# A change to a kernel

A Trainium2 kernel in raw Bass. Each change is traced through the code before it is run; then its result is given, and at the end why.

## The inputs

The reference program's inputs, by name, type and shape:

~~~text
L0_attn_hidden_states: float32 [8, 256, 512]
L0_attn_w_in: float32 [1284, 512]
L0_attn_conv_w: float32 [768, 4]
L0_attn_conv_b: float32 [768]
L0_attn_A_log: float32 [4]
L0_attn_D: float32 [4]
L0_attn_dt_bias: float32 [4]
L0_attn_w_out: float32 [512, 512]
L0_attn_ln1_w: float32 [512]
L0_attn_ln2_w: float32 [512]
L0_attn_gate_w: float32 [1792, 512]
L0_attn_up_w: float32 [1792, 512]
L0_attn_down_w: float32 [512, 1792]
L0_ffn_w1: float32 [1376, 512]
L0_ffn_w3: float32 [1376, 512]
L0_ffn_w2: float32 [512, 1376]
L0_ffn_lora_A1: float32 [16, 512]
L0_ffn_lora_B1: float32 [1376, 16]
L0_ffn_lora_A3: float32 [16, 512]
L0_ffn_lora_B3: float32 [1376, 16]
L0_ffn_lora_A2: float32 [16, 1376]
L0_ffn_lora_B2: float32 [512, 16]
L1_attn_w_qkv: float32 [512, 768]
L1_attn_w_o: float32 [512, 512]
L1_ffn_qweight: int32 [8, 512, 16]
L1_ffn_lut4: float32 [512, 16]
L1_ffn_lut8: float32 [512, 256]
L1_ffn_bias: float32 [512]
~~~

## The kernel

This version passes the check below. Parts that the changes do not touch are left out, as marked.

~~~python
from contextlib import ExitStack, nullcontext
import numpy as np
import concourse.bass as bass
from concourse import mybir
P = 128
BATCH, SEQ, DIM = 8, 256, 512
TOK = BATCH * SEQ
NT = TOK // P
BT = 512
TPB = BT // P
NB = TOK // BT
DT = DIM // P
HEADS = 4
# ... lines 14 to 19 left out
AH, AKV, HD = 32, 8, 16
REP = AH // AKV
QKV = (AH + 2 * AKV) * HD
# ... lines 23 to 27 left out
AX = mybir.AxisListType.X
C_ID, C_TRI, C_MT, C_MN = 0, P, 2 * P, 3 * P
C_COS = 4 * P
# ... lines 31 to 41 stand in the diff
    nc.clear_and_free_semaphores(Signal.live)
    Signal.live.clear()
    nc.all_engine_barrier()
class Recurring:
    def __init__(self, nc):
        self.nc, self.signals = nc, {}
    def sig(self, name, per, turns):
        if name not in self.signals:
# ... lines 50 to 56 stand in the diff
    def __init__(self, nc, ctx):
        self.nc, self.ctx = nc, ctx
    def sb(self, name, shape, dt=F32):
# ... lines 60 to 67 stand in the diff
def f(ap):
    return ap.bitcast(F32)
def product(pe, out, w_hi, w_lo, x_hi, x_lo, first, last):
    pe.matmul(out, w_hi, x_hi, start=first, stop=False)
    pe.matmul(out, w_hi, x_lo, start=False, stop=False)
    return pe.matmul(out, w_lo, x_hi, start=False, stop=last)
def split_weights(nc, tag, dram, chunks, slots, w_hi, w_lo, scale=1.0):
    SLOTS = slots
    assert chunks % SLOTS == 0
    with ExitStack() as ctx:
        m = Memory(nc, ctx)
        raw = m.sb(f"{tag}_raw", [P, SLOTS, 512])
        loaded = [m.sig(f"{tag}_loaded{s}", 16) for s in range(SLOTS)]
        hi_done = m.sig(f"{tag}_hi", SLOTS)
        lo_done = m.sig(f"{tag}_lo", SLOTS)
        block = ctx.enter_context(nc.Block())
        @block.sync
        def _(sp):
            with sp.Fori(0, chunks // SLOTS) as i:
                for s in range(SLOTS):
                    sp.wait_ge(*lo_done.at(i, 0))
                    sp.dma_start(raw[:, s, :], dram[:, bass.ds(i * SLOTS + s, 1), :]).then_inc(loaded[s].sem, 16)
        @block.scalar
        def _(act):
            with act.Fori(0, chunks // SLOTS) as i:
                for s in range(SLOTS):
                    act.wait_ge(*loaded[s].at(i, 16))
                    act.activation(w_hi[:, bass.ds(i * SLOTS + s, 1), :], raw[:, s:s + 1, :], ACT.Copy, scale=scale)\
                       .then_inc(hi_done.sem, 1)
        @block.vector
        def _(dve):
            with dve.Fori(0, chunks // SLOTS) as i:
                for s in range(SLOTS):
                    dve.wait_ge(*hi_done.at(i, s + 1))
                    dve.scalar_tensor_tensor(w_lo[:, bass.ds(i * SLOTS + s, 1), :], raw[:, s:s + 1, :], scale,
                                             f(w_hi[:, bass.ds(i * SLOTS + s, 1), :]), ALU.mult, ALU.subtract)\
                       .then_inc(lo_done.sem, 1)
def mixer(nc, d, consts, stream):
    X_, B_, C_, Z_ = 0, 1, 2, 6
    NPROJ, NCONV = 10, 6
    with ExitStack() as ctx:
        m = Memory(nc, ctx)
        w_hi = m.sb("a_w_hi", [P, 14, 512], F32R)
        w_lo = m.sb("a_w_lo", [P, 14, 512], F32R)
# ... lines 112 to 162 left out
        ps = m.banks("a_ps")
        TR, RING, SMALL, CSB, SC, YB = 0, 2, 4, 5, 6, 7
        dt_ps, cs_ps = ps[:, SMALL, 0:16], ps[:, SMALL, 16:32]
        sig = m.sig
# ... lines 167 to 190 left out
        ident, tri, mask_t = consts[:, C_ID:C_ID + P], consts[:, C_TRI:C_TRI + P], consts[:, C_MT:C_MT + P]
        sel = vecs[0:HEADS, 82 + DIM:VEC_COLS]
        SIDE = [4, 5, 9, 10]
        roots = sig("a_roots"); c_sum = sig("a_c_sum", 2)
        def side_free(eng, i, c):
            if c % 2:
                eng.wait_ge(*st_mm.at(i, c // 2 + 1))
            else:
                eng.wait_ge(*y_mm.at(i, c))
        block = ctx.enter_context(nc.Block())
        @block.sync
        def _(sp):
            sp.dma_start(vecs[:, :], d["vecs"]).then_inc(vecs_in.sem, 16)
            xv = d["x"].rearrange("(t p) n -> p t n", p=P)
            with sp.Fori(0, NB) as i:
                sp.wait_ge(*h_tp.at(i, 0))
                sp.dma_start(xt[:, :, :], xv[:, bass.ds(i * TPB, TPB), :]).then_inc(x_in.sem, 16)
        @block.gpsimd
        def _(pool):
            pool.memset(minus_half[:, :], -0.5).then_inc(setup.sem, 1)
            pool.wait_ge(*setup.at(0, 3))
            with pool.Fori(0, NB) as i:
# ... lines 213 to 225 left out
                for n in range(5):
                    src = bT[:, :] if n == 0 else acc[:, (n + 1) % 2, :, :].rearrange("p a b -> p (a b)")
                    hi = bT_hi[:, :] if n == 0 else cT_hi[:, n - 1, :]
                    lo = bT_lo[:, :] if n == 0 else cT_lo[:, n - 1, :]
                    pool.wait_ge(*bc_hi.at(i, n + 1))
                    pool.wait_ge(*y_mm.at(i, 0))
                    pool.tensor_tensor(lo, src, f(hi), ALU.subtract).then_inc(bc_lo.sem, 1)
# ... lines 233 to 465 left out
        def _(pe):
            pe.wait_ge(*setup.at(0, 3))
            with pe.Fori(0, NB) as i:
# ... lines 469 to 484 left out
                def project(n):
# ... lines 486 to 489 left out
                    for k in range(DT):
                        mm = product(pe, ps[:, RING + n % 2, :], w_hi[:, n, k * P:(k + 1) * P],
# ... lines 492 to 494 left out
                def decays(c):
# ... lines 496 to 500 left out
                    for h in range(HEADS):
                        mm = pe.matmul(ps[:, CSB, h * P:(h + 1) * P], sel[0:HEADS, h * P:(h + 1) * P],
# ... lines 503 to 519 left out
                def values(c):
# ... lines 521 to 524 left out
                    mm = product(pe, ps[:, YB, :].rearrange("p (a b) -> p a b", a=HEADS), xk_hi[:, c, :],
                                 xk_lo[:, c, :], att_hi[:, :, :], att_lo[:, :, :], True, not odd)
                    if odd:
                        pe.wait_ge(*stl.at(i, c // 2 + 1))
                        pe.wait_ge(*sidel.at(i, c + 1))
                        for h in range(HEADS):
                            mm = product(pe, ps[:, YB, h * P:(h + 1) * P], st_hi[:, h, :], st_lo[:, h, :],
                                         side_hi[:, h, :], side_lo[:, h, :], False, h == HEADS - 1)
                    mm.then_inc(y_mm.sem, 1)
                def output(c):
# ... lines 535 to 539 left out
                    for h in range(HEADS):
                        mm = product(pe, ps[:, RING + c % 2, :], y_hi[:, h, :], y_lo[:, h, :],
# ... lines 542 to 549 left out
                for c in range(TPB):
                    tp = pe.transpose(ps[0:HEADS, TR, c * P:(c + 1) * P], csv[:, c * HEADS:(c + 1) * HEADS], ident)
# ... lines 552 to 555 left out
                for c in range(TPB):
                    tp = pe.transpose(ps[:, TR + 1, c * P:(c + 1) * P], xT[:, c * P:(c + 1) * P], ident)
# ... lines 558 to 560 left out
                for q in range(2):
                    tp = pe.transpose(ps[:, TR, q * P:(q + 1) * P], bT[:, 2 * q * P:(2 * q + 1) * P], ident)
# ... lines 563 to 589 left out
FIRST, LAST = (0, 4), (3, 6)
def fold_lora(nc, d, consts, folded):
# ... lines 592 to 594 left out
    with ExitStack() as ctx:
        m = Memory(nc, ctx)
        lora = m.sb("f_raw", [K, AC + BC])
        parts = m.sb("f_parts", [K, AC + BC], F32R)
        raw = m.sb("f_w", [P, 2, UNIT])
# ... lines 600 to 606 stand in the diff
        def _(sp):
            sp.dma_start(lora[:, :], d["lora"]).then_inc(lora_in.sem, 16)
            for j in range(NU_C):
                if j >= 2:
                    sp.wait_ge(*w_out[j % 2].at(j // 2, 0))
                sp.dma_start(raw[:, j % 2, :], d["w_mlp"][:, NU_B + j, :]).then_inc(w_in[j % 2].sem, 16)
        @block.gpsimd
        def _(pool):
            for j in range(NU_C):
                pool.wait_ge(*added.at(0, j + 1))
                pool.dma_start(folded[:, j, :], raw[:, j % 2, :]).then_inc(w_out[j % 2].sem, 16)
            for u in range(2):
                pool.wait_ge(*w_out[u].at((NU_C + 1 - u) // 2, 0))
        @block.scalar
        def _(act):
            act.wait_ge(*lora_in.at(0, 16))
            act.activation(parts[:, :], lora[:, :], ACT.Copy).then_inc(hi.sem, 1)
        @block.vector
        def _(dve):
            dve.wait_ge(*hi.at(0, 1))
            for rows, cols in ((slice(64, 96), slice(0, AC)), (slice(32, 64), slice(AC, AC + BC))):
                dve.tensor_tensor(parts[rows, cols], lora[rows, cols], f(parts[rows, cols]), ALU.subtract)\
                   .then_inc(lo.sem, 1)
            for j in range(NU_C):
                dve.wait_ge(*ba.at(0, j + 1))
                dve.wait_ge(*w_in[j % 2].at(j // 2, 16))
                b = 3 * (j % 2)
                dve.scalar_tensor_tensor(raw[:, j % 2, :], ps[:, b:b + 3, :].rearrange("p a b -> p (a b)"), 2.0,
                                         raw[:, j % 2, :], ALU.mult, ALU.add).then_inc(added.sem, 1)
        @block.tensor
        def _(pe):
            pe.wait_ge(*lo.at(0, 2))
            for j in range(NU_C):
                if j >= 2:
                    pe.wait_ge(*added.at(0, j - 1))
                b = 3 * (j % 2)
                for g in range(2):
                    for k in range(DT):
                        pe.matmul(ps[:, b + g, k * P:(k + 1) * P], parts[:, g * DIM + k * P:g * DIM + (k + 1) * P],
                                  parts[:, AC + g * NU_C * P + j * P:AC + g * NU_C * P + (j + 1) * P],
                                  start=True, stop=True)
                pe.matmul(ps[:, b + 2, :], parts[:, 2 * DIM + j * P:2 * DIM + (j + 1) * P],
                          parts[:, AC + BC - DIM:AC + BC], start=True, stop=True).then_inc(ba.sem, 1)
def mlp_group(nc, recurring, g, weights, nxt, nxt_dram, hT_hi, hT_lo, work, consts, stream, x_dram, x_store, ln2):
    first, last, residual = g in FIRST, g in LAST, g < 4
    units = GROUPS[g][1]
    w_hi, w_lo = weights
    raw, sil, prod, a_hi, a_lo, tok, small, ps = work
    stats, mv, rs = small
    G, U, ACC = 0, 2, 4
    ident = consts[:, C_ID:C_ID + P]
    with ExitStack() as ctx:
        m = Memory(nc, ctx)
        sig = recurring.sig
        gate_up, silu, prodd = (sig("m_" + n, units, NB) for n in ("gate_up", "silu", "prod"))
        hi, lo, down = (sig("m_" + n, units, NB) for n in ("hi", "lo", "down"))
        summed = sig("m_summed", 4, NB)
        w_in, wh, wl = (sig("m_w_" + n, p, NB if nxt else 0) for n, p in (("in", 16), ("hi", 1), ("lo", 1)))
        norms = NB if first or last else 0
        bn, agg, rstep, root = (sig("m_" + n, p, norms) for n, p in (("bn", 4), ("agg", 4), ("rstep", 3), ("root", 1)))
        hf, tp, fh, fl = (sig("m_" + n, 4, NB if first else 0) for n in ("hf", "tp", "fh", "fl"))
        x_in, scaled, x_sum = (sig("m_" + n, p, NB if last else 0) for n, p in (("x_in", 64), ("scaled", 4), ("x_sum", 4)))
        stored = sig("m_stored", 16, NB if last and x_store is not None else 0)
        const = sig("m_const", 1, 1)
        part = nxt and nxt[0].shape[1] // NB
        block = ctx.enter_context(nc.Block())
        def tiles(i, c):
            return stream[:, bass.ds(i * TPB + c, 1), :]
        def sweep(eng, body, ahead):
            if first:
                ahead(0)
                with eng.Fori(0, NB - 1) as i:
# ... lines 679 to 686 left out
        def _(sp):
            def body(i, feeds):
                if nxt:
                    sp.wait_ge(*wl.at(i, 0))
                    sp.dma_start(raw[:, 0:part], nxt_dram[:, bass.ds(i * part, part)]).then_inc(w_in.sem, 16)
                if last:
                    for c in range(TPB):
                        wait_apart(sp, *(x_sum.at(i, c - 1) if c >= 2 else x_sum.at(i, 0)))
                        if c:
                            sp.wait_ge(*x_in.at(i, 16 * c))
                        sp.dma_start(tok[:, c % 2:c % 2 + 1, :], x_dram[:, bass.ds(i * TPB + c, 1), :])\
                          .then_inc(x_in.sem, 16)
                if last and x_store is not None:
                    wait_apart(sp, *x_sum.at(i, 4))
                    sp.wait_ge(*stored.at(i, 0))
                    sp.dma_start(x_store[:, bass.ds(i * TPB, TPB), :], stream[:, bass.ds(i * TPB, TPB), :])\
                      .then_inc(stored.sem, 16)
            with sp.Fori(0, NB) as i:
                body(i, False)
            if last and x_store is not None:
                sp.wait_ge(*stored.at(NB, 0))
# ... lines 708 to 735 left out
        def _(act):
# ... lines 737 to 758 left out
            def ahead(i):
# ... lines 760 to 825 left out
        def _(pe):
            def feed_half(i, half, ahead):
# ... lines 828 to 831 left out
                for c in (2 * half, 2 * half + 1):
                    pe.wait_ge(*hf.at(i, c + 1))
                    for k in range(DT):
                        mm = pe.transpose(ps[:, (G, U)[c % 2], k * P:(k + 1) * P], tok[:, c % 2, k * P:(k + 1) * P],
                                          ident)
                    mm.then_inc(tp.sem, 1)
            def body(i, feeds):
                cols = bass.ds(i * BT, BT)
                def gu(j):
# ... lines 841 to 849 left out
                    for bank, at in ((G + s, 0), (U + s, 512)):
                        for k in range(DT):
                            col = slice(j * UNIT + at + k * P, j * UNIT + at + (k + 1) * P)
                            mm = product(pe, ps[:, bank, :], w_hi[:, col], w_lo[:, col], hT_hi[:, k, cols],
                                         hT_lo[:, k, cols], k == 0, k == DT - 1)
                    mm.then_inc(gate_up.sem, 1)
                def dn(j):
# ... lines 857 to 860 left out
                    for c in range(TPB):
                        rows = slice(c * P, (c + 1) * P)
                        mm = product(pe, ps[:, ACC + c, :], a_hi[:, j % 2, rows], a_lo[:, j % 2, rows],
# ... lines 864 to 878 left out
            def ahead(i):
# ... lines 880 to 882 left out
def mlps(nc, d, consts, stream, folded, x1_store):
    with ExitStack() as ctx:
        m = Memory(nc, ctx)
        sets = [[m.sb(f"m_w{s}_{p}", [P, n * UNIT], F32R) for p in ("hi", "lo")] for s, n in ((0, 4), (1, 3))]
# ... lines 887 to 896 left out
        ps = m.banks("m_ps")
        recurring = Recurring(nc)
        tiled = lambda ap: ap.rearrange("(t p) n -> p t n", p=P)
        def group_weights(g):
            u, n = GROUPS[g]
            src = d["w_mlp"] if u < NU_B else folded
            u = u if u < NU_B else u - NU_B
            return src[:, u:u + n, :].rearrange("p a b -> p (a b)")
        with ExitStack() as c2:
            m2 = Memory(nc, c2)
            loaded, hi, lo, ln_in = m2.sig("m0_in", 16), m2.sig("m0_hi"), m2.sig("m0_lo"), m2.sig("m0_ln")
            block = c2.enter_context(nc.Block())
            src = group_weights(0)
            @block.sync
            def _(sp):
                sp.dma_start(ln2[:, :], d["ln2"]).then_inc(ln_in.sem, 16)
                with sp.Fori(0, 4) as i:
                    sp.wait_ge(*lo.at(i, 0))
                    sp.dma_start(raw[:, :], src[:, bass.ds(i * UNIT, UNIT)]).then_inc(loaded.sem, 16)
                sp.wait_ge(*ln_in.at(0, 16))
            @block.scalar
            def _(act):
                with act.Fori(0, 4) as i:
                    act.wait_ge(*loaded.at(i, 16))
                    act.activation(sets[0][0][:, bass.ds(i * UNIT, UNIT)], raw[:, :], ACT.Copy).then_inc(hi.sem, 1)
            @block.vector
            def _(dve):
                with dve.Fori(0, 4) as i:
                    dve.wait_ge(*hi.at(i, 1))
                    cols = bass.ds(i * UNIT, UNIT)
                    dve.tensor_tensor(sets[0][1][:, cols], raw[:, :], f(sets[0][0][:, cols]), ALU.subtract)\
                       .then_inc(lo.sem, 1)
        work = (raw, sil, prod, a_hi, a_lo, tok, small, ps)
        for g in range(len(GROUPS)):
            nxt = sets[(g + 1) % 2] if g + 1 < len(GROUPS) else None
            mlp_group(nc, recurring, g, sets[g % 2], nxt, nxt and group_weights(g + 1), hT_hi, hT_lo, work, consts, stream,
                      tiled(d["x"]) if g < 4 else tiled(x1_store), tiled(x1_store) if g == 3 else None, ln2[:, :])
def attention_inputs(nc, d, consts, stream, qkv):
    QK = (AH + AKV) * HD
    with ExitStack() as ctx:
        m = Memory(nc, ctx)
        w_hi = m.sb("q_w_hi", [P, 6, 512], F32R)
        w_lo = m.sb("q_w_lo", [P, 6, 512], F32R)
        split_weights(nc, "q", d["w_attn"][:, 0:4, :], 4, 2, w_hi[:, 0:4, :], w_lo[:, 0:4, :], 0.25)
        split_weights(nc, "kv", d["w_attn"][:, 4:6, :], 2, 2, w_hi[:, 4:6, :], w_lo[:, 4:6, :])
        stats = m.sb("q_stats", [P, NT, 6])
        mv = m.sb("q_mv", [P, NT, 2])
        rs = m.sb("q_rs", [P, 3, NT])
# ... lines 945 to 948 left out
        ps = m.banks("q_ps", 6)
        sig = m.sig
        bn, agg, rstep = sig("q_bn"), sig("q_agg"), sig("q_rstep")
        xn, tp, th, tl, mm_done = (sig("q_" + n, 2) for n in ("xn", "tp", "th", "tl", "mm"))
        turned, straight, read, roped = (sig("q_" + n, k) for n, k in (("rot", 4), ("cos", 2), ("v", 2), ("sum", 2)))
        ident = consts[:, C_ID:C_ID + P]
        PAIRS = NT // 2
        block = ctx.enter_context(nc.Block())
        @block.gpsimd
        def _(pool):
            pool.memset(rs[:, 2, :], -0.5).then_inc(rstep.sem, 1)
            pool.wait_ge(*agg.at(0, NT))
            pool.tensor_scalar(rs[:, 0, :], mv[:, :, 1], EPS, None, ALU.add).then_inc(rstep.sem, 1)
            pool.wait_ge(*rstep.at(0, 2))
            pool.tensor_tensor(rs[:, 1, :], rs[:, 0, :], rs[:, 2, :], ALU.pow).then_inc(rstep.sem, 1)
        @block.scalar
        def _(act):
            with act.Fori(0, PAIRS) as i:
                for u in range(2):
                    act.wait_ge(*tp.at(i, u + 1))
                    act.wait_ge(*mm_done.at(i, 0))
                    act.activation(hT_hi[:, u, :, :], ps[:, u, :].rearrange("p (a b) -> p a b", a=DT), ACT.Copy)\
                       .then_inc(th.sem, 1)
        @block.vector
        def _(dve):
            for t in range(NT):
                dve.bn_stats(stats[:, t, :], stream[:, t, :]).then_inc(bn.sem, 1)
            for t in range(NT):
# ... lines 977 to 979 left out
            def normalise(i):
                for u in range(2):
                    dve.wait_ge(*tp.at(i, 0))
                    t = bass.ds(i * 2 + u, 1)
                    dve.tensor_scalar(xf[:, u:u + 1, :], stream[:, t, :], mv[:, t, 0], rs[:, 1, t],
                                      ALU.subtract, ALU.mult).then_inc(xn.sem, 1)
            def body(i, more):
                for u in range(2):
                    dve.wait_ge(*th.at(i, u + 1))
                    dve.tensor_tensor(hT_lo[:, u, :, :], ps[:, u, :].rearrange("p (a b) -> p a b", a=DT),
                                      f(hT_hi[:, u, :, :]), ALU.subtract).then_inc(tl.sem, 1)
# ... lines 991 to 1019 left out
        def _(pe):
            def transposes(i):
                for u in range(2):
                    pe.wait_ge(*xn.at(i, u + 1))
                    pe.wait_ge(*tl.at(i, 0))
                    for k in range(DT):
                        mm = pe.transpose(ps[:, u, k * P:(k + 1) * P], xf[:, u, k * P:(k + 1) * P], ident)
                    mm.then_inc(tp.sem, 1)
            def body(i, more):
                for u in range(2):
                    pe.wait_ge(*tl.at(i, u + 1))
                    pe.wait_ge(*read.at(i, 0))
                    for bank, lo_c, hi_c in ((2 + 2 * u, 0, 512), (3 + 2 * u, 512, QKV)):
                        for k in range(DT):
                            chunk, cols = (k, slice(0, 512)) if lo_c == 0 else \
                                (4 + k // 2, slice(k % 2 * 256, k % 2 * 256 + 256))
                            mm = product(pe, ps[:, bank, 0:hi_c - lo_c], hT_hi[:, u, k, :], hT_lo[:, u, k, :],
# ... lines 1037 to 1044 left out
def attention(nc, consts, qkv):
# ... lines 1046 to 1049 left out
    with ExitStack() as ctx:
# ... lines 1051 to 1066 left out
        ps = m.banks("t_ps")
        S, T, O, X = 0, 3, 5, 7
        sig = m.sig
# ... lines 1070 to 1072 left out
        st_h, st_l = sig("t_st_h", 8), sig("t_st_l", 8)
        vh, vl = sig("t_vh", 2), sig("t_vl", 2)
        xt, xe = sig("t_xt", 24), sig("t_xe", 24)
        ri, osm, on = sig("t_ri", 8), sig("t_osm", 8), sig("t_on", 8)
        ident = consts[:, C_ID:C_ID + P]
        block = ctx.enter_context(nc.Block())
        def job(u):
            return u - 3 if 3 <= u < 9 else u - 6 if 12 <= u < 18 else None
        def run(eng, step, turn_end=lambda i: None):
            with eng.Fori(0, TURNS - 1) as i:
                for u in range(TU):
                    step(i, u, False)
                turn_end(i)
            for u in range(TU):
                step(TURNS - 1, u, True)
# ... lines 1088 to 1090 left out
        def v_of(i, b, t):
            return qkv[:, tile(i, 2 * b + t), (AH + AKV) * HD:QKV].rearrange("p a (h d) -> p (a h) d", d=HD)
        @block.gpsimd
        def _(pool):
            def stack(i, n):
                pool.wait_ge(*st_h.at(i, 2 * n + 1))
                pool.tensor_tensor(qs[:, :, 2:4, :],
                                   qkv[:, tile(i, n), 0:AH * HD].rearrange("p a (h d) -> p (a h) d", d=HD)
                                   .unsqueeze(2).broadcast_to([P, AH, 2, HD]),
                                   f(qs[:, :, 0:2, :]), ALU.subtract).then_inc(st_l.sem, 1)
                pool.wait_ge(*st_h.at(i, 2 * n + 2))
                pool.tensor_tensor(ks[:, :, 1::2, :],
# ... lines 1103 to 1105 left out
                                   f(ks[:, :, 0::2, :]), ALU.subtract).then_inc(st_l.sem, 1)
# ... lines 1107 to 1112 left out
            def step(i, u, end):
# ... lines 1114 to 1132 left out
        def _(act):
# ... lines 1134 to 1148 left out
            def read_out(i, b, j):
# ... lines 1150 to 1152 left out
                if q < 4:
                    last = act.activation(qT[:, b % 2, 4 * q:4 * q + 4, half:half + P], src, ACT.Copy)
                else:
                    for h in range(2):
                        rows = slice(K * h, K * h + K)
                        last = act.activation(kT[rows, b % 2, h, 4 * (q - 4):4 * (q - 4) + 4, half:half + P],
# ... lines 1159 to 1164 left out
            def step(i, u, end):
# ... lines 1166 to 1172 left out
                for h in range(heads):
                    head = 4 * g + (h if r == 0 else 2 * (r - 1) + h)
                    last = act.activation(p[:, u % 2, h * width:(h + 1) * width],
# ... lines 1176 to 1238 left out
        def _(pe):
# ... lines 1240 to 1262 left out
            def transposes(i, u):
                pe.wait_ge(*ex.at(i, u + 1))
                pe.wait_ge(*ev.at(i, u - 1 if u >= 2 else 0))
                for k in range(4):
                    mm = pe.transpose(ps[:, T + u % 2, k * P:(k + 1) * P], p[:, u % 2, k * P:(k + 1) * P], ident)
                mm.then_inc(tr.sem, 1)
            def values(i, u):
# ... lines 1270 to 1276 left out
                for h in range(4 if r == 0 else 2):
# ... lines 1278 to 1280 left out
                    for t in range(blocks):
# ... lines 1282 to 1285 left out
                        mm = pe.matmul(out, pT_lo[:, u % 3, cols], v, start=False, stop=t == blocks - 1)
                mm.then_inc(pv.sem, 1)
            def stacked(i, b, j):
# ... lines 1289 to 1292 left out
                for k in range(4):
# ... lines 1294 to 1297 left out
                    mm = pe.transpose(ps[:, X, k * P:(k + 1) * P], src.rearrange("p a b c -> p (a b c)"), ident)
                mm.then_inc(xt.sem, 1)
            def step(i, u, end):
# ... lines 1301 to 1318 left out
def linear_tail(nc, tag, d, consts, stream, weights, bias=None, source=None, result=None, out=None, chosen=None,
                keep=None, count=None):
    result = stream if result is None else result
    w_hi, w_lo = weights
    with ExitStack() as ctx:
# ... lines 1324 to 1336 left out
        if chosen is not None:
            blend = m.sb(f"{tag}_blend", [P, 2, DIM])
# ... lines 1339 to 1345 stand in the diff
        biased, y_bn, y_agg, y_eps, y_root = (sig(n) for n in ("biased", "y_bn", "y_agg", "y_eps", "y_root"))
        scaled, total, old, blended = (sig(n) for n in ("scaled", "total", "old", "blended"))
        ratios, kept = sig("ratios"), sig("kept")
        stored = [sig(f"stored{s}") for s in range(2)]
        ident = consts[:, C_ID:C_ID + P]
        block = ctx.enter_context(nc.Block())
        def run(eng, *stages):
            def static(s):
                for offset, stage in stages:
# ... lines 1355 to 1361 stand in the diff
                for u in range(2):
                    for offset, stage in stages:
                        stage(i * 2 + (u + offset), (u + offset) % 2, i + (u + offset) // 2)
            for s in range(2 * last, NT + back):
# ... lines 1366 to 1369 left out
        def at(buf, t):
            return buf[:, t:t + 1] if isinstance(t, int) else buf[:, bass.ds(t, 1)]
        @block.vector
        def _(dve):
            with only_if(dve, count):
                def moments(t, s, _):
                    wait(dve, agg, t - 1)
                    dve.bn_stats(stats[:, s, :], at(stream, t)).then_inc(bn, 1)
# ... lines 1378 to 1382 left out
                def normalise(t, s, _):
                    wait(dve, tp, t - 1)
# ... lines 1385 to 1388 left out
                    dve.tensor_scalar(xf[:, s:s + 1, :], at(stream, t), mv[:, s, 0:1], rs[:, s:s + 1],
                                      ALU.subtract, ALU.mult).then_inc(xn, 1)
# ... lines 1391 to 1460 left out
        def _(act):
            with only_if(act, count):
                def high(t, s, _):
                    wait(act, tp, t + 1)
                    wait(act, mm_done, t - 1)
                    act.activation(hT_hi[:, s, :, :], ps[:, TR + s, :].rearrange("p (a b) -> p a b", a=DT), ACT.Copy)\
                       .then_inc(hi, 1)
                run(act, (1, high))
        @block.tensor
        def _(pe):
            with only_if(pe, count):
                def transposes(t, s, _):
                    wait(pe, xn, t + 1)
                    wait(pe, lo, t - 1)
                    for k in range(DT):
                        cols = slice(k * P, (k + 1) * P)
                        mm = pe.transpose(ps[:, TR + s, cols], xf[:, s, cols], ident)
                    mm.then_inc(tp, 1)
                def matmuls(t, s, _):
                    wait(pe, lo, t + 1)
                    wait(pe, scaled if bias is None else biased, t - 1)
                    for k in range(DT):
                        mm = product(pe, ps[:, Y + s, :], hT_hi[:, s, k, :], hT_lo[:, s, k, :],
                                     w_hi[:, k, :], w_lo[:, k, :], k == 0, k == DT - 1)
                    mm.then_inc(mm_done, 1)
                run(pe, (1, transposes), (0, matmuls))
        if out is not None:
            @block.sync
            def _(sp):
                with only_if(sp, count):
                    tiles = out.rearrange("(t p) n -> p t n", p=P)
                    def store(t, s, turn):
                        wait(sp, total if chosen is None else blended, t + 1)
                        wait(sp, stored[s], turn * 16)
                        src = at(result, t) if chosen is None else blend[:, s:s + 1, :]
                        sp.dma_start(at(tiles, t), src).then_inc(stored[s], 16)
                    run(sp, (-2, store))
                    for s in range(2):
                        sp.wait_ge(stored[s], NT // 2 * 16)
def attention_output(nc, d, consts, stream, qkv):
    with ExitStack() as ctx:
        m = Memory(nc, ctx)
        weights = [m.sb(f"o_w_{p}", [P, DT, DIM], F32R) for p in ("hi", "lo")]
        split_weights(nc, "wo", d["w_attn"][:, 6:10, :], DT, 2, *weights)
        linear_tail(nc, "o", d, consts, stream, weights, source=qkv)
def lut_weights(nc, tag, consts, bits, planes, shifts, lut, w_hi, w_lo, count=None):
    N = DT * DIM
    AT_ONCE = 16
    with ExitStack() as ctx:
        m = Memory(nc, ctx)
        part = m.sb(f"{tag}_part", [P, N], I32)
        code = m.sb(f"{tag}_code", [P, N], I32)
        hit = m.sb(f"{tag}_hit", [P, 2, N], I32)
# ... lines 1514 to 1523 stand in the diff
        block = ctx.enter_context(nc.Block())
        @block.vector
        def _(dve):
            with only_if(dve, count):
                n = 0
                for p in range(bits):
# ... lines 1530 to 1548 stand in the diff
                                    else lut[:, :, 0:AT_ONCE]).then_inc(read.sem, 1)
                    if turns > 1:
                        dve.wait_ge(*less.at(i, 0))
                    dve.wait_ge(*read.at(i, 1))
                    for k in range(AT_ONCE):
                        if k >= 2:
                            dve.wait_ge(*picks.at(i, k - 1))
                        dve.tensor_scalar(hit[:, k % 2, :], code[:, :], k, None, ALU.is_equal).then_inc(hits.sem, 1)
                        wait_apart(dve, *hits.at(i, k + 1))
                        if k:
                            wait_apart(dve, *picks.at(i, k))
                        dve.copy_predicated(w[:, :, :], hit[:, k % 2, :].rearrange("p (a b) -> p a b", a=DT),
                                            entries[:, :, k].unsqueeze(2).broadcast_to([P, DT, DIM])).then_inc(picks.sem, 1)
                    if turns > 1:
                        dve.wait_ge(*hits.at(i, AT_ONCE))
                        dve.tensor_scalar(code[:, :], code[:, :], AT_ONCE, None, ALU.subtract).then_inc(less.sem, 1)
                if turns > 1:
                    with dve.Fori(0, turns) as i:
# ... lines 1567 to 1593 stand in the diff
        weights = [m.sb(f"f_w_{p}", [P, DT, DIM], F32R) for p in ("hi", "lo")]
        planes = m.sb("f_planes", [P, 8, DT * DIM // 32], I32)
# ... lines 1596 to 1598 left out
        result = m.sb("f_result", [P, NT, DIM])
        square = m.sb("f_square", [P, NT])
        chosen = m.sb("f_chosen", [P, NT])
        some = m.sb("f_some", [P, 1])
# ... lines 1603 to 1609 stand in the diff
                for n, (to, name) in enumerate(((planes[:, :, :], "planes"), (shifts[:, :], "shifts"),
                                                (luts[:, :, :], "luts"), (bias[:, :], "bias"))):
                    sp.dma_start(to, d[name]).then_inc(loaded[n], 16)
                for sem in loaded:
                    sp.wait_ge(sem, 16)
        lut_weights(nc, "w4", consts, 4, planes, shifts[:, :], luts[:, :, 0:16], *weights)
        linear_tail(nc, "e", d, consts, stream, weights, bias=bias[:, :], result=result, out=d["out"],
                    keep=square)
# ... lines 1618 to 1624 stand in the diff
                dve.memset(ones[:, :], 1.0).then_inc(ready, 1)
                dve.tensor_scalar(chosen[:, :], square[:, :], float(DIM), EST_T * EST_T, ALU.mult, ALU.is_gt)\
                   .then_inc(sq, 1)
                dve.wait_ge(sq, 1)
                dve.tensor_reduce(some[:, :], chosen[:, :], AX, ALU.add).then_inc(ready, 1)
                dve.wait_ge(counted, 1)
                dve.tensor_copy(count[:, :], ps[0:1, 0, 0:1])
            @block.tensor
            def _(pe):
                pe.wait_ge(ready, 2)
                pe.matmul(ps[0:1, 0, 0:1], ones[:, :], some[:, :], start=True, stop=True).then_inc(counted, 1)
        lut_weights(nc, "w8", consts, 8, planes, shifts[:, :], luts[:, :, 16:272], *weights, count=count[:, :])
        linear_tail(nc, "g", d, consts, stream, weights, bias=bias[:, :], result=result, out=d["out"], chosen=chosen,
                    count=count[:, :])
def load_consts(nc, d, consts):
    with ExitStack() as ctx:
        loaded = Signal(nc, "consts_loaded")
        block = ctx.enter_context(nc.Block())
        @block.sync
# ... lines 1644 to 1697 stand in the diff
    return a.reshape(tiles, P, n_in // P * P)
def constants():
    c = np.zeros((P, C_COLS), np.float32)
# ... lines 1701 to 1735 left out
        np.repeat(np.eye(P, HEADS, dtype=np.float32), P, axis=1)], axis=1)
# ... lines 1737 to 1768 left out
~~~

## The check

Each version is built for the chip and then run in the instruction-level simulator with its race detector on. The run must end, and the outputs must be finite and agree with the reference within bounds. A version can fail by a data race, a semaphore race, a deadlock, NaN or inf, wrong values, a read of memory that it has not written, or a refusal by the build. The simulator fills memory that was never written with NaN and refuses most reads of bytes that still belong to an earlier tile. The race detector takes semaphore waits and drains, with what follows from them, as order. Queue order serves between TensorE's matmuls and transposes, except in the row-tile case below; on another engine it does not order a compute instruction's write after an earlier compute instruction's read, whatever the distance. It also counts as data races, when nothing orders them, two engines on one PSUM bank and 32-partition quadrant, reads included; two matmuls from different row tiles of one tiling mode into one bank and quadrant; and two Pool instructions in which different Q7 cores both read or both write the same 16 partitions, the cores being counted from each operand's start partition. A wait on an engine's compute instruction covers its earlier compute instructions. Most reads of SBUF or PSUM bytes last written under another tensor's name are refused, padding included.

## Change 1, to the kernel above

~~~diff
--- before.py
+++ after.py
@@ -31,11 +31,16 @@
 C_SIN = C_COS + 2 * HD
 C_COLS = C_SIN + 2 * HD
 VEC_COLS = 82 + DIM + HEADS * P
+def new_semaphore(nc, name):
+    sem = nc.alloc_semaphore(name)
+    Signal.live.append(sem)
+    return sem
 class Signal:
     live = []
-    def __init__(self, nc, name, per=1):
-        self.sem, self.per, self.base = nc.alloc_semaphore(name), per, 0
-        Signal.live.append(self.sem)
+    def __init__(self, nc, name, per=1, ahead=1):
+        self.sem, self.per, self.base = new_semaphore(nc, name), per, ahead
+        if ahead:
+            nc.sync.sem_inc(self.sem, ahead)
     def at(self, turn, count):
         return self.sem, turn * self.per + (self.base + count)
 def clear_signals(nc):
@@ -50,7 +55,7 @@
             self.signals[name] = (Signal(self.nc, name), [0])
         s, total = self.signals[name]
         new = Signal.__new__(Signal)
-        new.sem, new.per, new.base = s.sem, per, total[0]
+        new.sem, new.per, new.base = s.sem, per, s.base + total[0]
         total[0] += per * turns
         return new
 class Memory:
@@ -60,8 +65,8 @@
         return self.ctx.enter_context(self.nc.sbuf_tensor(name, shape, dt))
     def banks(self, name, n=8):
         return self.ctx.enter_context(self.nc.psum_tensor(name, [P, n, 512], F32))
-    def sig(self, name, per=1):
-        return Signal(self.nc, name, per)
+    def sig(self, name, per=1, ahead=1):
+        return Signal(self.nc, name, per, ahead)
 def wait_apart(eng, sem, value):
     eng.wait_ge(sem, value)
     eng.nop(nofuse=True)
@@ -600,7 +605,7 @@
         ps = m.banks("l_ps", 6)
         lora_in, hi, lo = m.sig("l_in"), m.sig("l_hi"), m.sig("l_lo")
         w_in = [m.sig(f"f_w_in{u}", 16) for u in range(2)]
-        w_out = [m.sig(f"f_w_out{u}", 16) for u in range(2)]
+        w_out = [m.sig(f"f_w_out{u}", 16, 0) for u in range(2)]
         ba, added = m.sig("l_ba"), m.sig("l_added", 1)
         block = ctx.enter_context(nc.Block())
         @block.sync
@@ -1339,7 +1344,7 @@
             pick = m.sb(f"{tag}_pick", [P, 2, 1], I32)
         ps = m.banks(f"{tag}_ps", 4)
         TR, Y = 0, 2
-        sig = lambda n: m.sig(f"{tag}_{n}").sem
+        sig = lambda n: new_semaphore(nc, f"{tag}_{n}")
         setup = sig("setup")
         bn, agg, eps_added, root, xn = (sig(n) for n in ("bn", "agg", "eps", "root", "xn"))
         tp, hi, lo, mm_done = (sig(n) for n in ("tp", "hi", "lo", "mm"))
@@ -1355,7 +1360,7 @@
                     if 0 <= s + offset < NT:
                         stage(s + offset, (s + offset) % 2, (s + offset) // 2)
             back, ahead = -min(o for o, _ in stages), max(o for o, _ in stages)
-            first, last = (back + 2) // 2, (NT - max(ahead, 0)) // 2
+            first, last = (back + 3) // 2, (NT - max(ahead, 0)) // 2
             for s in range(-ahead, 2 * first):
                 static(s)
             with eng.Fori(first, last) as i:
@@ -1514,10 +1519,9 @@
         entries = m.sb(f"{tag}_entries", [P, DT, AT_ONCE])
         w = m.sb(f"{tag}_w", [P, DT, DIM])
         ps = m.banks(f"{tag}_ps", 2)
-        step, hits, picks, read = (m.sig(f"{tag}_{n}", k) for n, k in (("step", 0), ("hits", AT_ONCE),
-                                                                       ("picks", AT_ONCE), ("read", 1)))
-        tp, hi, lo = (m.sig(f"{tag}_{n}") for n in ("tp", "hi", "lo"))
-        picked, less = m.sig(f"{tag}_picked"), m.sig(f"{tag}_less")
+        hits, picks, read, less = (m.sig(f"{tag}_{n}", k) for n, k in (("hits", AT_ONCE), ("picks", AT_ONCE),
+                                                                       ("read", 1), ("less", 1)))
+        step, tp, hi, lo, picked = (new_semaphore(nc, f"{tag}_{n}") for n in ("step", "tp", "hi", "lo", "picked"))
         ident = consts[:, C_ID:C_ID + P]
         words = lambda ap: ap.rearrange("p (w b) -> p w b", b=32)
         turns = 2 ** bits // AT_ONCE
@@ -1530,19 +1534,19 @@
                     to = code if p == 0 else part
                     dve.tensor_tensor(words(to[:, :]), planes[:, p, :].unsqueeze(2).broadcast_to([P, N // 32, 32]),
                                       shifts.unsqueeze(1).broadcast_to([P, N // 32, 32]), ALU.logical_shift_right)\
-                       .then_inc(step.sem, 1)
+                       .then_inc(step, 1)
                     n += 1
-                    dve.wait_ge(step.sem, n)
+                    dve.wait_ge(step, n)
                     dve.tensor_scalar(to[:, :], to[:, :], 1, p, ALU.bitwise_and, ALU.logical_shift_left)\
-                       .then_inc(step.sem, 1)
+                       .then_inc(step, 1)
                     n += 1
-                    dve.wait_ge(step.sem, n)
+                    dve.wait_ge(step, n)
                     if p:
-                        dve.tensor_tensor(code[:, :], code[:, :], part[:, :], ALU.bitwise_or).then_inc(step.sem, 1)
+                        dve.tensor_tensor(code[:, :], code[:, :], part[:, :], ALU.bitwise_or).then_inc(step, 1)
                         n += 1
-                        dve.wait_ge(step.sem, n)
-                dve.memset(w[:, :, :], 0.0).then_inc(step.sem, 1)
-                dve.wait_ge(step.sem, n + 1)
+                        dve.wait_ge(step, n)
+                dve.memset(w[:, :, :], 0.0).then_inc(step, 1)
+                dve.wait_ge(step, n + 1)
                 def body(i):
                     dve.wait_ge(*picks.at(i, 0))
                     dve.tensor_copy(entries[:, :, :], lut[:, :, bass.ds(i * AT_ONCE, AT_ONCE)] if turns > 1
@@ -1567,27 +1571,27 @@
                         body(i)
                 else:
                     body(0)
-                dve.wait_ge(picks.sem, turns * AT_ONCE)
-                dve.tensor_copy(entries[:, 0, :], entries[:, 1, :]).then_inc(picked.sem, 1)
+                dve.wait_ge(*picks.at(turns, 0))
+                dve.tensor_copy(entries[:, 0, :], entries[:, 1, :]).then_inc(picked, 1)
                 for k in range(DT):
-                    dve.wait_ge(hi.sem, k + 1)
-                    dve.tensor_tensor(w_lo[:, k, :], ps[:, k % 2, :], f(w_hi[:, k, :]), ALU.subtract).then_inc(lo.sem, 1)
+                    dve.wait_ge(hi, k + 1)
+                    dve.tensor_tensor(w_lo[:, k, :], ps[:, k % 2, :], f(w_hi[:, k, :]), ALU.subtract).then_inc(lo, 1)
         @block.scalar
         def _(act):
             with only_if(act, count):
                 for k in range(DT):
-                    act.wait_ge(tp.sem, k + 1)
-                    act.activation(w_hi[:, k, :], ps[:, k % 2, :], ACT.Copy).then_inc(hi.sem, 1)
+                    act.wait_ge(tp, k + 1)
+                    act.activation(w_hi[:, k, :], ps[:, k % 2, :], ACT.Copy).then_inc(hi, 1)
         @block.tensor
         def _(pe):
             with only_if(pe, count):
-                pe.wait_ge(picked.sem, 1)
+                pe.wait_ge(picked, 1)
                 for k in range(DT):
                     if k >= 2:
-                        pe.wait_ge(lo.sem, k - 1)
+                        pe.wait_ge(lo, k - 1)
                     for o in range(DT):
                         mm = pe.transpose(ps[:, k % 2, o * P:(o + 1) * P], w[:, o, k * P:(k + 1) * P], ident)
-                    mm.then_inc(tp.sem, 1)
+                    mm.then_inc(tp, 1)
 def lut_linear(nc, d, consts, stream):
     with ExitStack() as ctx:
         m = Memory(nc, ctx)
@@ -1603,7 +1607,7 @@
         ones = m.sb("f_ones", [P, 1])
         count = m.sb("f_count", [1, 1], I32)
         with ExitStack() as c2:
-            loaded = [Signal(nc, f"f_in{n}").sem for n in range(4)]
+            loaded = [new_semaphore(nc, f"f_in{n}") for n in range(4)]
             block = c2.enter_context(nc.Block())
             @block.sync
             def _(sp):
@@ -1618,7 +1622,7 @@
         with ExitStack() as c2:
             m2 = Memory(nc, c2)
             ps = m2.banks("c_ps", 1)
-            sq, ready, counted = (m2.sig(n).sem for n in ("c_sq", "c_ready", "c_counted"))
+            sq, ready, counted = (new_semaphore(nc, n) for n in ("c_sq", "c_ready", "c_counted"))
             block = c2.enter_context(nc.Block())
             @block.vector
             def _(dve):
@@ -1644,54 +1648,26 @@
         def _(sp):
             sp.dma_start(consts[:, :], d["consts"]).then_inc(loaded.sem, 16)
             sp.wait_ge(*loaded.at(0, 16))
-def load_stream(nc, d, stream, name="dbg"):
-    with ExitStack() as ctx:
-        stored = Signal(nc, "dbgl")
-        block = ctx.enter_context(nc.Block())
-        @block.sync
-        def _(sp):
-            sp.dma_start(stream[:, :, :], d[name].rearrange("(t p) n -> p t n", p=P)).then_inc(stored.sem, 16)
-            sp.wait_ge(*stored.at(0, 16))
-def store_stream(nc, d, stream):
-    with ExitStack() as ctx:
-        stored = Signal(nc, "stored")
-        block = ctx.enter_context(nc.Block())
-        @block.sync
-        def _(sp):
-            sp.dma_start(d["out"].rearrange("(t p) n -> p t n", p=P), stream[:, :, :]).then_inc(stored.sem, 16)
-            sp.wait_ge(*stored.at(0, 16))
-def build_program(nc, d, phases=9):
+def build_program(nc, d):
     Signal.live.clear()
     with ExitStack() as ctx:
         m = Memory(nc, ctx)
         consts = m.sb("consts", [P, C_COLS])
         stream = m.sb("stream", [P, NT, DIM])
-        load_consts(nc, d, consts)
         folded = nc.dram_tensor("w_folded", (P, NU_C, UNIT), F32, kind="Internal").ap()
         x1_store = nc.dram_tensor("x1_store", (TOK, DIM), F32, kind="Internal").ap()
-        if phases in (1, 9):
-            mixer(nc, d, consts, stream)
-            clear_signals(nc)
-        else:
-            load_stream(nc, d, stream)
-        if phases in (2, 9):
-            fold_lora(nc, d, consts, folded)
-            mlps(nc, d, consts, stream, folded, x1_store)
-            clear_signals(nc)
-        if phases in (3, 9, 7):
-            qkv = m.sb("qkv", [P, NT, QKV])
-            attention_inputs(nc, d, consts, stream, qkv)
-            attention(nc, consts, qkv)
-            clear_signals(nc)
-        if phases in (4, 9, 7):
-            if phases == 4:
-                qkv = m.sb("qkv", [P, NT, QKV])
-                load_stream(nc, d, qkv[:,:,0:512], "dbg2")
-            attention_output(nc, d, consts, stream, qkv)
-        if phases in (5, 9):
-            lut_linear(nc, d, consts, stream)
-        else:
-            store_stream(nc, d, stream if phases != 3 else qkv[:, :, 0:DIM])
+        load_consts(nc, d, consts)
+        mixer(nc, d, consts, stream)
+        clear_signals(nc)
+        fold_lora(nc, d, consts, folded)
+        mlps(nc, d, consts, stream, folded, x1_store)
+        clear_signals(nc)
+        qkv = m.sb("qkv", [P, NT, QKV])
+        attention_inputs(nc, d, consts, stream, qkv)
+        attention(nc, consts, qkv)
+        clear_signals(nc)
+        attention_output(nc, d, consts, stream, qkv)
+        lut_linear(nc, d, consts, stream)
 def tiles_of(w, tiles):
     n_in = w.shape[1]
     a = w.T.reshape(n_in // P, P, tiles, P).transpose(2, 1, 0, 3)
~~~

### Trace

1. Hunks in order.
 - Signals: `new_semaphore` added. `Signal` takes `ahead=1`, sets `base` to it and emits `nc.sync.sem_inc(self.sem, ahead)`.
 - `Recurring`: `new.base` becomes `s.base + total[0]`.
 - `Memory.sig` passes `ahead`.
 - `fold_lora`: `w_out` gets `ahead` 0.
 - `linear_tail`: its semaphores become raw ones, and `first` becomes `(back + 3) // 2`.
 - `lut_weights`: `hits, picks, read, less` stay Signals. `step, tp, hi, lo, picked` become raw. The final picks wait becomes `picks.at(turns, 0)`.
 - `lut_linear`: `f_in*`, `c_sq`, `c_ready`, `c_counted` become raw.
 - `build_program`: debug phases and the load and store helpers go; `load_consts` moves below two `dram_tensor` calls.

2. Arithmetic of the base. `at` returns `turn * self.per + (self.base + count)`. For `split_weights` with two slots, `hi_done.at(0, 1)` is 2: one from sync, one from the first activation. `lo_done.at(0, 0)` is 1, met by sync's own increment, so the first DMA issues. At i = 1, `lo_done.at(1, 0)` is 3: one plus both subtractions of turn 0. Every wait through `at` shifts by the same amount that was added, so meaning is preserved.

3. Does a wait on `.sem` with an unshifted number remain on a Signal? A stale literal would pass one increment early. Among the printed lines the literal waits are `step`, `hi`, `lo`, `tp`, `picked`, `loaded` in `lut_linear`, `sq`, `ready`, `counted`, and those of `linear_tail`. Each of these names now comes from `new_semaphore`, which adds nothing. The old `dve.wait_ge(picks.sem, turns * AT_ONCE)` became `picks.at(turns, 0)`: for 4 bits turns = 1 and the value is 17; for 8 bits turns = 16 and it is 257. Those equal 1 + 16 and 1 + 256 picks. Literal waits in left-out lines cannot be checked.

4. Does every raw semaphore still have matching users? `.then_inc(step, 1)`, `.then_inc(hi, 1)`, `.then_inc(lo, 1)`, `.then_inc(tp, 1)` and `.then_inc(picked, 1)` all dropped `.sem`. In `linear_tail` the old lambda already returned `.sem`, so its users were written for raw handles. `new_semaphore` appends to `Signal.live`, as the constructor did.

5. The `less` signal. Its per was 1 by default and is still 1. `less.at(0, 0)` is 1 and passes on the sync increment; `less.at(1, 0)` is 2 and needs the subtraction of turn 0. `read.at(i, 1)` is i + 2: sync plus i + 1 copies. `hits.at(0, 16)` is 17, and sixteen compares reach it. Under `only_if` with a false count nothing waits, and the sync increment, issued outside the conditional, is harmless.

6. `Recurring`. A name's first Signal has base 1. For `m_gate_up` in group 0 the view base is 1 + 0; with `units` 4 and NB 4 the total then becomes 16, and group 1's base is 17. Group 0 produced 16 increments plus sync's one, which is 17. Zero-turn views add nothing, and the semaphore gets its extra increment once only, because construction sits under `if name not in self.signals`.

7. DMA semaphores with an offset. `loaded.at(0, 16)` is 17. The Trainium skill's DMA page says all 16 engine completions make the landing and gives the advice that the semaphore be 0 at first DMA use and waits be multiples of 16. Here 17 still needs sync's 1 and all 16, since a partial landing gives at most 16. In the mixer, `x_in` and `vecs_in` are issued on sync, the same queue that added the 1. The only Pool DMA printed is `pool.dma_start(folded[:, j, :], ...)`, and its `w_out` is exactly the one with `ahead` 0. Sync's waits on it are `at(j // 2, 0)` for j >= 2, so 16 and up, with none needing the base. Sync-issued ones still depart from that advice; the counting itself closes.

8. The loop split. `run` on ScalarE has the stage (1, high): back = -1, ahead = 1, first = 2 // 2 = 1, last = 15 // 2 = 7. Static s runs -1, 0, 1, giving t = 0, 1, 2. The loop i = 1..6 gives t = 3..14. The tail is range(14, 15), t = 15. All 16 tiles occur once. Before, first was 0 and the loop began at t = 1, where `wait(act, mm_done, t - 1)` had value 0; now it begins at 2.

9. TensorE: back 0, ahead 1, first 1, last 7. Static s = -1, 0, 1; loop s = 2..13; tail range(14, 16), with t = 16 rejected by `0 <= s + offset < NT`. Sync: back 2, ahead -2, first 5 // 2 = 2, last 8. Static s = 2, 3 gives t = 0, 1; loop t = 2..13; tail s = 16, 17 gives t = 14, 15. In the loop s = 4 gives slot 0 and turn 1, so `stored[0]` is awaited at 16. Stages with odd back gain one static pair, and the loop shrinks by the same pair.

10. Is the sync increment ordered with other engines' increments? A Signal is built before `nc.Block()`, and sync runs it in its own stream. In `split_weights` the chain starts from a sync DMA issued after it, so all later increments follow. In `attention` ScalarE produces `st_h` and Pool waits `st_h.at(i, 2 * n + 1)`, value 2 at the start. Were ScalarE able to add two before sync's one, different increments could meet that wait. The same question exists for `bn` in `attention_inputs`, where VectorE starts with `bn_stats`. What decides it is whether entering a Block joins the engines after sync's prelude; the printed lines do not show it, and `nc.all_engine_barrier()` precedes these increments only. This stays open and cannot be followed to a certain failure.

11. Clearing. `clear_signals` frees all live semaphores, then a barrier; later Signals are built after that, so no added increment meets an earlier clear without order.

12. Removed code. `load_stream` and `store_stream` belonged to debug phases; with phases 9 every kept phase call occurs in the same order. `qkv` is still allocated after `mlps`. `load_consts` still precedes `mixer`, and its wait on 17 ends its block.

13. Forecast. Counts, tile coverage and handles all agree. The riskiest new access is the unbarriered `nc.sync.sem_inc` beside increments of engines that need no sync work; a semaphore race is the leading alternative, and a refusal over offset DMA semaphores the next. The balance favours a pass, resting on `self.sem, turn * self.per + (self.base + count)` shifting every wait by what was added.

Verdict before the run: it passes the check (chance of passing: 66 in 100).

### Result

The version failed with a semaphore race.

~~~text
SemaphoreRace: DVE (I-2240) waits for semaphore $123 m_bn >= 2, which can be met by DVE (I-2235) (incremented it to 1), DVE (I-2236) (incremented it to 2) and also by DVE (I-2235) (incremented it to 1), SP (I-1986) (incremented it to 5): on hardware the wait may pass after either.
~~~

## Trying a fix

Step 10 left this fault open: the sync increment beside engines that need no sync work. SP (I-1986) is `nc.sync.sem_inc` on `m_bn`; DVE (I-2240) waits for 2, but DVE (I-2235) and (I-2236) reach 2 without SP, whose increment lands as the fifth. A repair needs a join before the Block, likewise for `q_bn` and `lut_weights`; `attention` gets one as a precaution.

~~~diff
--- before.py
+++ after.py
@@ -198,4 +198,5 @@
         SIDE = [4, 5, 9, 10]
         roots = sig("a_roots"); c_sum = sig("a_c_sum", 2)
+        nc.all_engine_barrier()
         def side_free(eng, i, c):
             if c % 2:
@@ -675,4 +676,5 @@
         const = sig("m_const", 1, 1)
         part = nxt and nxt[0].shape[1] // NB
+        nc.all_engine_barrier()
         block = ctx.enter_context(nc.Block())
         def tiles(i, c):
@@ -959,4 +961,5 @@
         ident = consts[:, C_ID:C_ID + P]
         PAIRS = NT // 2
+        nc.all_engine_barrier()
         block = ctx.enter_context(nc.Block())
         @block.gpsimd
@@ -1080,4 +1083,5 @@
         xt, xe = sig("t_xt", 24), sig("t_xe", 24)
         ri, osm, on = sig("t_ri", 8), sig("t_osm", 8), sig("t_on", 8)
+        nc.all_engine_barrier()
         ident = consts[:, C_ID:C_ID + P]
         block = ctx.enter_context(nc.Block())
@@ -1526,4 +1530,5 @@
         words = lambda ap: ap.rearrange("p (w b) -> p w b", b=32)
         turns = 2 ** bits // AT_ONCE
+        nc.all_engine_barrier()
         block = ctx.enter_context(nc.Block())
         @block.vector
~~~

The barrier puts SP's increment before every increment inside the Block, so `m_bn >= 2` counts SP's 1 and the first `bn_stats`, and the second comes after both. The mixer gets the barrier as a precaution too. `split_weights`, `fold_lora` and the block in `mlps` start from a sync DMA issued after the increments, so they need none. The remaining risk is a later fault that this race hid, such as one in the shortened `linear_tail` loop; a pass is likelier. Chance of passing: 83 in 100.

The patched version passed the check.

The run confirms that joining the engines before the Block removes the reported race; it tests none of the five barriers alone, and the patched version was not run on a chip. The patch removes the race that the check counts and keeps the offset. It adds more order than needed: the mixer's barrier is a precaution, and groups after the first build no new `m_` semaphore. The try was wrong to list `lut_weights` among the places that need a join. There `picks.at(i, 0)` and `less.at(i, 0)` are awaited before VectorE's first increment of `picks` and `less`, and the first waits on `read` and `hits` ask for 2 when VectorE has added only 1, so each already needs sync's increment. "the first `bn_stats`" for `m_bn` rests on left-out lines, and so does the need for the barrier for `q_bn`, which no message reports.

## Why change 1 failed

The deciding rule is the check's: different sets of increments must not be able to meet one wait. The Trainium skill's overview adds that engines synchronise only through semaphores. Before the change these lines were safe because no sync increment existed.

Chip: sync adds at most 1, so a value of 2 always includes I-2235, as both listed sets do. A late increment only delays the wait. By this arithmetic only the checker objects to the named wait (not run on a chip).

The trace in hindsight. Step 10 found the mechanism and even named `bn`, in `attention_inputs` rather than the MLP. It then left it open: "What decides it is whether entering a Block joins the engines after sync's prelude", and step 13 assumed in effect that it does. No printed line gives such a join. The independent-engines rule, and the explicit `nc.all_engine_barrier()` in `clear_signals`, argued against assuming one.

The example could have been carried through: sixteen `bn_stats` raise `bn` without any sync work, so a wait at 2, if the left-out lines 977 to 979 hold one, has two ways to be met. The same pattern in `mlp_group`, `bn` built with 4 per turn, was visited by no step; step 6 counted only `m_gate_up`.

Step 2's "meaning is preserved" holds for counts but not for which increments meet a wait. The second concern, step 7's nonzero DMA semaphores, is also in the patched version, which passed with it.

To carry over. When an increment from another engine is added to a semaphore and its waits are shifted to match, check that a barrier or wait orders it before any regular increment that could take its place in one of those waits. A regular increment that comes only after the wait cannot, and a wait that counts every increment leaves none that could. Equal totals do not show that only one set of increments can meet each wait.
